# A change to a kernel

A Trainium2 kernel in raw Bass. Each change is traced through the code before it is run; then its result is given, and at the end why.

## The inputs

From the reference program:

~~~python
kernel_name = 'mk_decoder_preln_d1_seqx_r4_8d1f09'
~~~

The reference program's inputs, by name, type and shape:

~~~text
x: float32 [32, 112, 512]
ctx_1024: float32 [32, 375, 256]
mask_BxS2_bf1: bool [32, 375]
L0_attn_Wq: float32 [512, 512]
L0_attn_bq: float32 [512]
L0_attn_Wk: float32 [512, 64]
L0_attn_bk: float32 [64]
L0_attn_Wv: float32 [512, 64]
L0_attn_bv: float32 [64]
L0_attn_Wo: float32 [512, 512]
L0_attn_bo: float32 [512]
L0_xattn_Wq: float32 [512, 2048]
L0_xattn_Wk: float32 [256, 1024]
L0_xattn_Wv: float32 [256, 1024]
L0_xattn_Wo: float32 [2048, 512]
L0_ffn_wg: float32 [512, 8]
L0_ffn_W: float32 [8, 512, 512]
L0_ffn_b: float32 [8, 512]
~~~

## The kernel

This version passes the check below. Parts that the changes do not touch are left out, as marked.

~~~python
from contextlib import ExitStack, contextmanager
import numpy as np
import concourse.bass as bass
from concourse import mybir
F32 = mybir.dt.float32
F32R = mybir.dt.float32r
I32 = mybir.dt.int32
U32 = mybir.dt.uint32
ALU = mybir.AluOpType
ACT = mybir.ActivationFunctionType
AX = mybir.AxisListType
P = 128
HI, LO = 0, 1
PASSES = ((HI, HI), (HI, LO), (LO, HI))
NEG = 1.0e30
class Turn:
    def __init__(self, at, reg=None):
        self.at, self.reg = at, reg
    def count(self, per, more):
        if self.reg is None:
            return self.at * per + more
        return self.reg * per + (self.at * per + more)
    def before(self):
        return Turn(self.at - 1, self.reg)
# ... lines 25 to 32 left out
    def sem(name):
        used.append(nc.alloc_semaphore(name=f"{phase}_{name}"))
        return used[-1]
# ... lines 36 to 38 left out
class Fills:
# ... lines 40 to 54 left out
    def before(self, turn, kinds=None):
# ... lines 56 to 65 left out
    def until(self, turn, fill, kinds=None):
        flat = self.flat(self.which(turn))
        n = flat.index(fill) + 1
        return self.before(turn, kinds) + sum(kinds is None or f[0] in kinds for f in flat[:n])
    def bank(self, turn, fill):
        base = self.before(Turn(1) if turn.reg is not None else turn)
        return (base + self.flat(self.which(turn)).index(fill)) % self.banks
    def free(self, turn, fill):
# ... lines 74 to 82 stand in the diff
    QT, KT = WIN // 2 + R1, WIN // 2 + WIN
    TB = 4
    TURNS = B // TB
    SCALE = float(1.0 / np.sqrt(D))
    EPS = 1e-5
    KQ = [("K", 0)] + [("Q", m) for m in range(KC)]
    HEAD = [[("N", s) for s in range(TB)] + KQ]
# ... lines 90 to 102 left out
    def back(turn, s, n):
        return (turn, s - n) if s >= n else (turn.before(), s - n + TB)
    with ExitStack() as stack:
        def sb(name, shape, dt=F32):
            return stack.enter_context(nc.sbuf_tensor(f"w_{name}", shape, dt))
        sem = stack.enter_context(semaphores(nc, "w"))
# ... lines 109 to 115 left out
        ident = sb("ident", [P, P])
# ... lines 117 to 135 left out
        R = blanks.shape[1]
# ... lines 137 to 144 left out
        ps_t = [bank(f"ps_t{u}") for u in range(2)]
# ... lines 146 to 148 left out
        ident_done, power_ready, zeroed = sem("ident"), sem("power"), sem("zeroed")
# ... lines 150 to 152 left out
        copied = [sem(f"copied{n}") for n in range(len(copies))]
# ... lines 154 to 158 left out
        scores_ready, top_ready, less_ready, exp_ready = sem("scores"), sem("top"), sem("less"), sem("exp")
        total_ready, inv_ready, normed = sem("total"), sem("inv"), sem("normed")
# ... lines 161 to 166 stand in the diff
            for n in range(2):
                stages.append(([(w[n * half * P:(n + 1) * half * P, :].rearrange("(c p) n -> p c n", p=P), None)],
                               [dst[:, a, n * half:(n + 1) * half, :] for a in (HI, LO)], half))
# ... lines 170 to 179 left out
        with nc.Block() as block:
            loop = TURNS - 2
            @block.sync
            def _(sp):
# ... lines 184 to 186 left out
                def load_xa(turn, s, free):
# ... lines 188 to 191 left out
                    sp.dma_start(xa[:, s, :], x[bass.ds(n, 1)].rearrange("a t c -> (a t) c")).then_inc(xa_in[s], 16)
                def load_xr(turn, s):
                    n = row(turn, s)
                    if not (turn.reg is None and turn.at == 0):
                        sp.wait_ge(h2_ready, turn.count(TB, s + 1 - TB))
                        sp.nop(nofuse=True)
# ... lines 198 to 203 stand in the diff
                    if what == "kv":
                        for src, (j, e) in kv_src:
                            at = staged(n, 2 * KC)[:, j * KC:(j + 1) * KC, e * kv:(e + 1) * kv]
                            sp.dma_start(at, src).then_inc(w_in[n % ROOMS], 16)
                    else:
                        sp.dma_start(staged(n, half), what[0][0][0]).then_inc(w_in[n % ROOMS], 16)
# ... lines 210 to 214 left out
                for e in range(2):
                    sp.dma_start(bks[e * kv:(e + 1) * kv, :], bk.rearrange("(p a) -> p a", a=1)).then_inc(b_in, 16)
                    sp.dma_start(bvs[e * kv:(e + 1) * kv, :], bv.rearrange("(p a) -> p a", a=1)).then_inc(b_in, 16)
                sp.dma_start(bos[:], bo.rearrange("(a n) -> a n", a=1).to_broadcast([T, C])).then_inc(b_in, 16)
# ... lines 219 to 221 left out
                def store_x1(turn, s, at, f):
# ... lines 223 to 226 left out
                    sp.dma_start(x1[bass.ds(n, 1)].rearrange("a t c -> (a t) c"), xr[:, s, :]).then_inc(x1_out[s], 16)
                def store_h2(turn, s, at, f):
                    t = turn.count(TB * T, (s - 1) * T)
                    t = sp.snap(t) if turn.reg is not None else t
                    sp.wait_ge(fill_done, fills.until(at, f))
# ... lines 232 to 240 left out
                def turn_of(turn, last=False):
                    for s, fs in enumerate(fills.lists[fills.which(turn)]):
                        if s == 0 and not last:
# ... lines 244 to 251 stand in the diff
                for n in range(rest.shape[0] // P):
                    sp.dma_start(blanks[n * P:(n + 1) * P, :], blank[:]).then_inc(blank_out, 16)
                    sp.dma_start(rest[n * P:(n + 1) * P, :], blank[:, 0:C]).then_inc(blank_out, 16)
# ... lines 255 to 260 stand in the diff
                for s in range(TB):
                    sp.wait_ge(x1_out[s], 16 * TURNS)
                for s in range(2):
                    sp.wait_ge(h2_out[s], 16 * TURNS)
            B_ALL = 16 * (KC + 5)
            @block.gpsimd
            def _(pool):
                make_identity(pool, ident[:], ident_done)
                pool.wait_ge(power_ready, 1)
                def factors(turn, s, mv, rs, nb, mv_ready, ve_ready, pw_ready, rs_ready):
                    par = s % 2
                    pool.wait_ge(mv_ready, turn.count(TB, s + 1))
                    pool.nop(nofuse=True)
                    pool.tensor_scalar(rs[:, par, :], mv[:, par, 1:2], EPS, None, ALU.add).then_inc(ve_ready, 1)
                    pool.wait_ge(ve_ready, turn.count(TB, s + 1))
                    pool.nop(nofuse=True)
                    pool.tensor_tensor(rs[:, par, :], rs[:, par, :], power[0:T, :], ALU.pow).then_inc(pw_ready, 1)
                    pool.wait_ge(pw_ready, turn.count(TB, s + 1))
# ... lines 279 to 284 left out
                    factors(turn, s, mv2, rs2, nb2, mv2_ready, ve2_ready, pw2_ready, rs2_ready)
                def add_bias(turn, s):
# ... lines 287 to 292 stand in the diff
                        pool.nop(nofuse=True)
                        pool.tensor_tensor(probs[0:T, u], probs[0:T, u],
                                           inv[:, u, :].unsqueeze(2).to_broadcast([T, HEADS // 2, WIN]),
                                           ALU.mult).then_inc(normed, 1)
                def turn_of(turn, last=False):
                    first = turn.reg is None and turn.at == 0
                    for s in range(TB):
# ... lines 300 to 303 left out
                        if not last:
                            for n in AHEAD[s][1]:
                                factors1(Turn(turn.at + 1, turn.reg), n)
                        if not (first and s < 1):
# ... lines 308 to 313 stand in the diff
                    factors1(Turn(0), s)
                for a in (HI, LO):
# ... lines 316 to 350 left out
            def _(act):
# ... lines 352 to 355 left out
                def fill(turn, f):
# ... lines 357 to 364 left out
                    if f[0] == "M" and f[1] % 2 and not (turn.reg is None and turn.at == 0):
                        act.wait_ge(h2_out[((f[1] - 3) % TB) // 2], turn.count(16, 0) if f[1] == 3 else turn.count(16, -16))
# ... lines 367 to 378 left out
                def probsT(turn, s):
                    for u in range(2):
                        act.wait_ge(probsT_ready, turn.count(8, 2 * s + u + 1))
# ... lines 382 to 387 stand in the diff
                        act.activation(probs[0:T, u], probs[0:T, u], ACT.Exp, scale=SCALE).then_inc(exp_ready, 1)
                def norm(turn, s, xin, rs, nb, h, rs_ready, free, done):
                    par = s % 2
                    act.wait_ge(rs_ready, turn.count(TB, s + 1))
                    if free is not None:
                        act.wait_ge(fill_ready, free)
                    act.activation(h[0:T, par, :], xin[:, s, :], ACT.Identity, bias=nb[:, par, :], scale=rs[:, par, :]) \
                        .then_inc(done, 1)
# ... lines 396 to 409 left out
                def step(turn, s, fs, kinds):
                    first = turn.reg is None and turn.at == 0
                    if "T" in kinds and not (first and s < 1):
                        probsT(*back(turn, s, 1))
                    if not (first and s < 3):
# ... lines 415 to 420 stand in the diff
                            norm1(Turn(turn.at + 1, turn.reg), n)
                    for f in fs:
# ... lines 423 to 460 left out
                turn_of(Turn(TURNS - 1))
                for s, fs in enumerate(TAIL):
# ... lines 463 to 468 stand in the diff
                    last = dve.memset(qb[:, a, :, :, 0:R0].bitcast(F32), 0.0)
                last.then_inc(zeroed, 1)
                def split(n, what):
                    dve.wait_ge(w_hi, n + 1)
                    if what == "kv":
                        dve.tensor_tensor(wk[:, LO], staged(n, 2 * KC)[:, 0:KC], wk[:, HI].bitcast(F32), ALU.subtract)
                        dve.tensor_tensor(wv[:, LO], staged(n, 2 * KC)[:, KC:2 * KC], wv[:, HI].bitcast(F32),
                                          ALU.subtract).then_inc(w_lo, 1)
# ... lines 477 to 479 left out
                def stats(turn, s, xin, st, mv, st_ready, mv_ready):
                    dve.bn_stats(st[:, s % 2, :], xin[:, s, :]).then_inc(st_ready, 1)
                    dve.wait_ge(st_ready, turn.count(TB, s + 1))
                    dve.nop(nofuse=True)
                    dve.bn_aggr(mv[:, s % 2, :], st[:, s % 2, :]).then_inc(mv_ready, 1)
                def stats1(turn, s):
                    dve.wait_ge(xa_in[s], turn.count(16, 16))
# ... lines 487 to 587 left out
            def _(pe):
# ... lines 589 to 593 left out
                def fill(turn, f):
# ... lines 595 to 624 left out
                    elif kind == "A":
# ... lines 626 to 629 left out
                        rows = out[:, 0:KC * T].rearrange("p (c t) -> p c t", c=KC)
# ... lines 631 to 635 left out
                    else:
                        at, s = back(turn, n, 2)
                        a_turn, a_step = (at, s + 1) if s + 1 < TB else (Turn(at.at + 1, at.reg), 0)
                        pe.wait_ge(fill_done, fills.until(a_turn, ("A", a_step)))
# ... lines 640 to 643 left out
                    last.then_inc(fill_ready, 1)
                def scores(turn, s):
                    if s == 0:
                        pe.wait_ge(fill_done, fills.until(turn.before(), ("Q", KC - 1)))
                    for u in range(2):
                        if not (turn.reg is None and turn.at == 0 and s == 0):
                            pe.wait_ge(less_ready, turn.count(8, 2 * s + u - 1))
                        for m in range(2 * u, 2 * u + 2):
                            last = product(ps_s[u][0:T, (m % 2) * 4 * WIN:(m % 2 + 1) * 4 * WIN],
# ... lines 653 to 659 stand in the diff
                            pe.wait_ge(pT_lo, turn.count(8, 2 * s + u - 1))
                        for c in range(4):
                            last = pe.transpose(ps_t[u][:, c * T:(c + 1) * T],
# ... lines 663 to 665 left out
                def turn_of(turn):
                    first = turn.reg is None and turn.at == 0
                    for s, fs in enumerate(fills.lists[fills.which(turn)]):
# ... lines 669 to 674 stand in the diff
                    fill(Turn(-1), ("N", s))
# ... lines 676 to 682 left out
                turn_of(Turn(TURNS - 1))
                for s, fs in enumerate(TAIL):
                    if s == 0:
# ... lines 686 to 697 stand in the diff
    EPS = 1e-5
    R = result.shape[1]
    MEAN, RSTD, GATE = range(C, C + 3)
    HALVES = 2
    SE = S + S % 2
    CHUNKS = [(k, min(P, SE - k)) for k in range(0, SE, P)]
    NKC = len(CHUNKS)
    WIDE = NKC * P
    T2 = 2 * T
    QUAD = 4
    VRING = NKC + 1
    T4 = QUAD * T
    NB = HALVES * B
    STEPS = NB * G
    TILES = B * T // P
# ... lines 713 to 716 left out
    def last_batch(tile):
        half, k = divmod(tile, TILES)
# ... lines 719 to 725 left out
    def early_fills(i):
        b, g = divmod(i, G)
        return [("K", b + 1, g)] if b + 1 < NB else []
# ... lines 729 to 736 stand in the diff
            out += [("V", b, c) for c in range(1, NKC)]
        out += [("R", t, 0) for t in tiles_at(i - 1)] + [("L", t, 0) for t in tiles_at(i - 3)]
        if b % QUAD == QUAD - 1 and b + 1 < NB:
            out += [("Q", b // QUAD + 1, 2 * g + h) for h in range(2)]
        return out
    def after(i):
# ... lines 743 to 752 stand in the diff
        for back in (1, 0):
            b, g = divmod(i, G)
            b, g = b - back, g + G * back
            if b in TILE_OF:
                out += [(TILE_OF[b], h0, h1) for h0, h1 in ROWS_AT.get(g, [])]
# ... lines 758 to 765 stand in the diff
    PLACE = {f: n for n, f in enumerate(ORDER)}
    assert len(PLACE) == len(ORDER) and sum(f[0] == "L" for f in ORDER) == TILES
    HALVED = {f: n for n, f in enumerate(f for f in ORDER if f[0] not in "RL")}
    BANKS = 2
    def until(f):
        return PLACE[f] + 1
    def halved(f):
        return HALVED[f] + 1
# ... lines 774 to 776 left out
        at = b * T % RING
# ... lines 778 to 797 left out
    def split_all(kind, half):
        return max(SPLIT_NO[(kind, half, n)] for n in range(PIECES[kind])) + 1
    def x_piece(i):
        b, g = divmod(i, G)
# ... lines 802 to 808 stand in the diff
        sem = stack.enter_context(semaphores(nc, "x"))
        wk = sb("wk", [P, 2, CC, G * D], F32R)
        wv = sb("wv", [P, 2, CC, G * D], F32R)
        wq = sb("wq", [P, 2, KC, H * D], F32R)
# ... lines 813 to 825 stand in the diff
        oT = sb("oT", [P, 2, H, RING], F32R)
        probs = sb("probs", [P, 4, WIDE])
        pT = sb("pT", [P, 2, NKC, T2], F32R)
# ... lines 829 to 841 left out
        ps_t = [bank(f"ps_t{h}") for h in range(2)]
        ps_o = bank("ps_o")
        ps_r = bank("ps_r")
        ps_f = [bank(f"ps_f{n}") for n in range(BANKS)]
# ... lines 846 to 853 stand in the diff
        mrow_ready = sem("mrow_ready")
        scores_ready, masked, bias_ready, exp_ready = sem("scores"), sem("masked"), sem("bias_ready"), sem("exp")
        total_ready, inv_ready, normed, probsT_ready = sem("total"), sem("inv_ready"), sem("normed"), sem("probsT")
        pT_hi, pT_lo, pv_ready, o_hi, o_lo = sem("pT_hi"), sem("pT_lo"), sem("pv"), sem("o_hi"), sem("o_lo")
        fill_ready, fill_hi, fill_done = sem("fill_ready"), sem("fill_hi"), sem("fill_done")
# ... lines 859 to 865 left out
        def weight(piece):
            kind, half, n = piece
            return [{"k": lambda: wk[:, a, :, n * D:(n + 1) * D], "v": lambda: wv[:, a, n, :], "q": lambda: wq[:, a, n, :],
                     "o": lambda: wo[:, a, 2 * n:2 * n + 2, :]}[kind]() for a in (HI, LO)]
        def weight_source(piece):
            kind, half, n = piece
# ... lines 872 to 877 left out
            rows = half * H * D + 2 * n * D
# ... lines 879 to 881 left out
        def source(f, b):
            kind, at, n = f
            if kind == "K":
                return b[:, 0:SE], [kT[:, a, n, :] for a in (HI, LO)]
# ... lines 886 to 894 stand in the diff
            @block.sync
            def _(sp):
# ... lines 897 to 921 stand in the diff
                        sp.wait_ge(fill_ready, until(("Q", quad - 1, H - 1)))
                    t = quad * T4 % (B * T)
                    sp.dma_start(xT[:, LO].bitcast(F32), h2T[:, :, t:t + T4].rearrange("c p t -> p c t")) \
                        .then_inc(x_in, 16)
                def load_base(tile):
# ... lines 927 to 930 left out
                    if tile >= TILES + 2:
                        sp.wait_ge(kept[tile % 2], 16 * ((tile - TILES) // 2))
                    sp.dma_start(sums[:, tile % 2, 0:C], tile_rows(base if tile < TILES else mid, tile)) \
                        .then_inc(base_in[tile % 2], 16)
                def store(tile):
                    if tile < TILES:
                        sp.wait_ge(rows_added, tile + 1)
                        sp.dma_start(tile_rows(mid, tile), sums[:, tile % 2, 0:C]).then_inc(stored[tile % 2], 16)
                    else:
                        t = tile - TILES
                        sp.wait_ge(gate_ready, t + 1)
# ... lines 942 to 962 stand in the diff
                    if b % QUAD == 0 and b // QUAD + 1 < NB // QUAD:
                        load_x(b // QUAD + 1)
                    if b == B - 4:
# ... lines 966 to 972 stand in the diff
                        for n in range(PIECES["v"]):
# ... lines 974 to 982 left out
                    if b + 2 < NB:
                        load_mask(b + 2)
                    if b == B - 2:
# ... lines 986 to 995 stand in the diff
                        load_base(TILE_OF[b])
                store(TILE_OF[NB - 2])
                load_base(TILE_OF[NB])
# ... lines 999 to 1029 left out
            def _(act):
                def split(piece):
                    kind, half, n = piece
                    hi, lo = weight(piece)
                    act.wait_ge(w_in[kind, n], 16 * (half + 1))
                    act.activation(hi, lo.bitcast(F32), ACT.Copy).then_inc(w_hi, 1)
                def split_x(quad, c):
                    act.wait_ge(x_in, 16 * (quad + 1))
                    act.activation(xT[:, HI, c], xT[:, LO, c].bitcast(F32), ACT.Copy).then_inc(x_hi, 1)
                def gate_weights(t):
                    act.wait_ge(less_ready, t + 1)
                    act.activation(weight_of[:], logits[:, t, :], ACT.Exp, bias=less[:, 1:2], scale=1.0,
                                   accum_out=sums[:, t % 2, GATE:GATE + 1]).then_inc(weights_ready, 1)
                def fill(f):
                    if f[0] == "L":
                        return
                    act.wait_ge(fill_ready, until(f))
                    if f[0] == "R":
# ... lines 1048 to 1055 stand in the diff
                    for h in range(2):
                        act.wait_ge(probsT_ready, 2 * i + h + 1)
                        if i:
                            act.wait_ge(pv_ready, i)
                        act.activation(pT[:, HI, :, h * T:(h + 1) * T],
                                       ps_t[h][:, 0:NKC * T].rearrange("p (c t) -> p c t", c=NKC),
                                       ACT.Copy).then_inc(pT_hi, 1)
                def out(i):
                    b, g = divmod(i, G)
                    act.wait_ge(pv_ready, i + 1)
                    rows = ps_o[:, 0:T2].rearrange("p (h t) -> p h t", h=2)
# ... lines 1067 to 1069 left out
                def exps(i):
                    for h in range(2):
                        n = 2 * i + h
                        m = n % 4
                        act.wait_ge(bias_ready, n + 1)
                        act.activation(probs[0:T, m, 0:SE], probs[0:T, m, 0:SE], ACT.Exp, bias=bias[:, m:m + 1], scale=SCALE,
# ... lines 1076 to 1091 stand in the diff
                    for f in early_fills(i):
                        fill(f)
# ... lines 1094 to 1110 left out
                for i in TAIL:
                    for f in after(i):
                        fill(f)
                    for t in tiles_at(i - 4):
# ... lines 1115 to 1121 stand in the diff
                def split(piece):
                    hi, lo = weight(piece)
                    dve.wait_ge(w_hi, SPLIT_NO[piece] + 1)
                    dve.tensor_tensor(lo, lo.bitcast(F32), hi.bitcast(F32), ALU.subtract).then_inc(w_lo, 1)
                def split_x(quad, c):
                    dve.wait_ge(x_hi, KC * quad + c + 1)
                    dve.tensor_tensor(xT[:, LO, c], xT[:, LO, c].bitcast(F32), xT[:, HI, c].bitcast(F32),
                                      ALU.subtract).then_inc(x_lo, 1)
# ... lines 1130 to 1185 left out
                def probsT(i):
                    for h in range(2):
                        dve.wait_ge(pT_hi, 2 * i + h + 1)
                        dve.tensor_tensor(pT[:, LO, :, h * T:(h + 1) * T],
                                          ps_t[h][:, 0:NKC * T].rearrange("p (c t) -> p c t", c=NKC),
                                          pT[:, HI, :, h * T:(h + 1) * T].bitcast(F32), ALU.subtract).then_inc(pT_lo, 1)
                def out(i):
                    b, g = divmod(i, G)
                    dve.wait_ge(o_hi, i + 1)
                    rows = ps_o[:, 0:T2].rearrange("p (h t) -> p h t", h=2)
# ... lines 1196 to 1199 left out
                def inverses(i):
                    for h in range(2):
# ... lines 1202 to 1205 left out
                            .then_inc(total_ready, 1)
                        dve.wait_ge(total_ready, n + 1)
# ... lines 1208 to 1223 stand in the diff
                    maxima(i)
                    for t in tiles_at(i - 1):
# ... lines 1226 to 1264 left out
            def _(pe):
                pe.wait_ge(ident_done, 2)
                seen = [0]
                def weights(kind, half, piece=None):
                    n = split_all(kind, half) if piece is None else SPLIT_NO[kind, half, piece] + 1
                    if seen[0] < n:
                        pe.wait_ge(w_lo, n)
                        seen[0] = n
# ... lines 1273 to 1276 left out
                def fill(f):
                    kind, at, n = f
                    if PLACE[f] >= BANKS:
# ... lines 1280 to 1282 left out
                        elif held[0] == "L":
                            pe.wait_ge(logit_kept, held[1] + 1)
# ... lines 1285 to 1297 stand in the diff
                    elif kind == "L":
                        pe.wait_ge(wg_in, 16)
# ... lines 1300 to 1312 stand in the diff
                        weights("v", at // B)
                        k, rows = CHUNKS[n]
                        last = product(out[0:rows, 0:G * D], [(ctxT[:, at % 2, a, c, k:k + rows], wv[:, b_, c, :])
# ... lines 1316 to 1325 left out
                    last.then_inc(fill_ready, 1)
                def rows(tile, h0, h1):
                    if h0 == 0:
                        weights("o", tile // TILES)
                        pe.wait_ge(o_lo, G * (last_batch(tile) + 1) if tile < HALVES * TILES - 1 else STEPS - 2)
# ... lines 1331 to 1352 left out
                def probsT(i):
                    for h in range(2):
                        n = 2 * i + h
                        pe.wait_ge(normed, n + 1)
                        if i:
                            pe.wait_ge(pT_lo, n - 1)
# ... lines 1359 to 1362 left out
                def pv(i):
                    b, g = divmod(i, G)
                    if g == 0:
                        pe.wait_ge(fill_done, halved(("V", b, NKC - 1)))
                    pe.wait_ge(pT_lo, 2 * i + 2)
                    if i:
                        pe.wait_ge(o_lo, i)
                    product(ps_o[:, 0:T2], [(v[0:rows, a, v_slot(b, c), g * D:(g + 1) * D], pT[0:rows, b_, c, :])
# ... lines 1371 to 1377 stand in the diff
                        fill(f)
# ... lines 1379 to 1401 left out
def expert_ffn(nc, B, T, C, x2r, kept, logits, W, b, out):
    N = B * T
    R = x2r.shape[1]
    MEAN, RSTD, GATE = range(C, C + 3)
    KC = C // P
    E = W.shape[0]
    TILES = N // P
    SLOTS = TILES + E - 1
    BF16 = mybir.dt.bfloat16
    U = 7
# ... lines 1412 to 1414 left out
    with ExitStack() as stack:
        def sb(name, shape, dt=F32):
            return stack.enter_context(nc.sbuf_tensor(f"m_{name}", shape, dt))
        def bank(name):
            return stack.enter_context(nc.psum_tensor(f"m_{name}", [P, 512], F32))
        sem = stack.enter_context(semaphores(nc, "m", kept))
# ... lines 1421 to 1423 left out
        rows = sb("rows", [P, U, R])
# ... lines 1425 to 1427 left out
        ident = sb("ident", [P, P])
# ... lines 1429 to 1431 left out
        before = sb("before", [P, E, TILES])
# ... lines 1433 to 1451 left out
        own = sb("own", [P, 1])
# ... lines 1453 to 1459 left out
        ps_t = [bank(f"t{n}") for n in range(2)]
# ... lines 1461 to 1481 left out
        with nc.Block() as block:
# ... lines 1483 to 1551 left out
            def _(dve):
                count = [0]
# ... lines 1554 to 1684 left out
                def transpose(k):
                    pe.wait_ge(h_ready, k + 1)
                    if k == 0:
                        pe.wait_ge(w_lo, UNITS - POOLED)
                        pe.wait_ge(w_pooled, POOLED)
                    if k >= 2:
                        pe.wait_ge(rT_lo, k - 1)
                    for c in range(KC):
                        last = pe.transpose(ps_t[k % 2][:, c * P:(c + 1) * P], h[:, k % 2, c * P:(c + 1) * P], ident[:])
                    last.then_inc(rT_ready, 1)
# ... lines 1695 to 1711 left out
def decoder_block(nc, x, ctx_1024, mask, attn_Wq, attn_bq, attn_Wk, attn_bk, attn_Wv, attn_bv, attn_Wo, attn_bo,
                  xattn_Wq, xattn_Wk, xattn_Wv, xattn_Wo, ffn_wg, ffn_W, ffn_b, out):
    B, T, C = x.shape
    S = ctx_1024.shape[1]
    E = ffn_W.shape[0]
    N = B * T
    def scratch(name, shape):
        return nc.dram_tensor(name, shape, F32, kind="Internal").ap()
    x1 = scratch("x1", [B, T, C])
    h2T = scratch("h2T", [C // P, P, N])
    x1_half = scratch("x1_half", [B, T, C])
    x2r = scratch("x2r", [out.shape[0], C + 3])
    own, copies = [], []
# ... lines 1725 to 1736 stand in the diff
        'L0_attn_bv', 'L0_attn_Wo', 'L0_attn_bo', 'L0_xattn_Wq', 'L0_xattn_Wk', 'L0_xattn_Wv', 'L0_xattn_Wo',
        'L0_ffn_wg', 'L0_ffn_W', 'L0_ffn_b']
_OUTS = [((32 * 112 + 4 * P, 512), 'float32')]
def kernel(**inputs):
# ... lines 1741 to 1750 left out
    for i, (shape, dtype) in enumerate(_OUTS):
# ... lines 1752 to 1756 left out
    B, T, C = inputs['x'].shape
    return got[0][:B * T].reshape(B, T, C)
~~~

## The check

Each version is built for the chip and then run in the instruction-level simulator with its race detector on. The run must end, and the outputs must be finite and agree with the reference within bounds. A version can fail by a data race, a semaphore race, a deadlock, NaN or inf, wrong values, a read of memory that it has not written, or a refusal by the build. The simulator fills memory that was never written with NaN and refuses most reads of bytes that still belong to an earlier tile.

## Change 1, to the kernel above

~~~diff
--- before.py
+++ after.py
@@ -74,9 +74,14 @@
         if turn.reg is None and self.until(turn, fill) <= self.banks:
             return 0
         return self.until(turn, fill) - self.banks
-def window_attention(nc, B, T, x, Wq, bq, Wk, bk, Wv, bv, Wo, bo, x1, h2T, blanks, rest, copies):
+def window_attention(nc, B, T, x, Wq, bq, Wk, bk, Wv, bv, Wo, bo, x1, h2T, blanks, rest, copies, ctx, ctxs,
+                     ctxn, craw, ctxT):
     C = x.shape[2]
     KC = C // P
+    S, CD = ctx.shape[1:]
+    CC, SE = ctxT.shape[3:]
+    CHUNKS = [(k, min(P, SE - k)) for k in range(0, SE, P)]
+    ROT = 2
     WIN, D = 64, 32
     HEADS = C // D
     R0, R1 = WIN, T - WIN
@@ -161,6 +166,9 @@
         probsT_ready, pT_hi, pT_lo = sem("probsT"), sem("pT_hi"), sem("pT_lo")
         biased = sem("biased")
         fill_ready, fill_hi, fill_done = sem("fill_ready"), sem("fill_hi"), sem("fill_done")
+        ctx_padded, ctx_in, ctx_ready, ctx_raw, ctx_lo = (sem("ctx_padded"), sem("ctx_in"), sem("ctx_ready"),
+                                                          sem("ctx_raw"), sem("ctx_lo"))
+        ctx_out = [sem(f"ctx_out{n}") for n in range(2)]
         half = KC // 2
         stages = []
         for w, dst in ((Wq, wq), (Wo, wo)):
@@ -198,6 +206,29 @@
                         sp.wait_ge(x1_out[s], turn.count(16, 0))
                         sp.nop(nofuse=True)
                     sp.dma_start(xr[:, s, :], x[bass.ds(n, 1)].rearrange("a t c -> (a t) c")).then_inc(xr_in[s], 16)
+                def ctx_row(turn, s):
+                    if turn.reg is None:
+                        return (turn.count(TB, s) + ROT) % B
+                    return sp.snap(turn.count(TB, s + ROT))
+                def load_ctx(turn, s):
+                    n = ctx_row(turn, s)
+                    if turn.reg is None and (turn.at, s) == (0, 0):
+                        sp.wait_ge(ctx_padded, 1)
+                    else:
+                        sp.wait_ge(ctx_ready, turn.count(TB, s))
+                        sp.nop(nofuse=True)
+                    whole = S // P * P
+                    sp.dma_start(ctxn[:, 0:S // P, :],
+                                 ctx[bass.ds(n, 1), 0:whole, :].rearrange("a (c p) d -> p (a c) d", p=P)) \
+                        .then_inc(ctx_in, 16)
+                    sp.dma_start(ctxn[0:S - whole, S // P, :], ctx[bass.ds(n, 1), whole:S, :].rearrange("a k d -> (a k) d")) \
+                        .then_inc(ctx_in, 16)
+                def store_ctx(turn, s):
+                    n = ctx_row(turn, s)
+                    sp.wait_ge(ctx_lo, turn.count(TB, s + 1))
+                    sp.nop(nofuse=True)
+                    sp.dma_start(ctxs[bass.ds(n, 1)].rearrange("a p k -> (a p) k"),
+                                 ctxT[:, s % 2].rearrange("p a c s -> p (a c s)").bitcast(F32)).then_inc(ctx_out[s % 2], 16)
                 for s in range(TB):
                     load_xa(Turn(0), s, None)
                 def load_w(n, what):
@@ -244,8 +275,13 @@
                             for n in range(TB):
                                 load_xa(Turn(turn.at + 1, turn.reg), n, turn.count(TB, n + 1))
                         load_xr(turn, s)
+                        if not (turn.reg is None and turn.at == TURNS - 1 and s == TB - 1):
+                            load_ctx(*((turn, s + 1) if s + 1 < TB else (Turn(turn.at + 1, turn.reg), 0)))
+                        if not (turn.reg is None and turn.at == 0 and s == 0):
+                            store_ctx(*back(turn, s, 1))
                         stores(turn, s, fs)
                 sp.wait_ge(blank_made, 1)
+                load_ctx(Turn(0), 0)
                 turn_of(Turn(0))
                 with sp.Fori(0, loop) as j:
                     turn_of(Turn(1, j))
@@ -255,6 +291,10 @@
                 turn_of(Turn(TURNS - 1), last=True)
                 for s, fs in enumerate(TAIL):
                     stores(Turn(TURNS), s, fs)
+                    if s == 0:
+                        store_ctx(Turn(TURNS - 1), TB - 1)
+                for done in ctx_out:
+                    sp.wait_ge(done, 16 * (B // 2))
                 sp.wait_ge(blank_out, 32 * (rest.shape[0] // P))
                 for done in copied:
                     sp.wait_ge(done, 16)
@@ -287,6 +327,11 @@
                     pool.wait_ge(xr_in[s], turn.count(16, 16))
                     pool.nop(nofuse=True)
                     pool.tensor_tensor(xr[:, s, :], xr[:, s, :], bos[:], ALU.add).then_inc(biased, 1)
+                def low_ctx(turn, s):
+                    pool.wait_ge(ctx_raw, turn.count(TB, s + 1))
+                    pool.nop(nofuse=True)
+                    hi, lo = (ctxT[:, s % 2, a].rearrange("p c s -> p (c s)") for a in (HI, LO))
+                    pool.tensor_tensor(lo, craw, hi.bitcast(F32), ALU.subtract).then_inc(ctx_lo, 1)
                 def normalise(turn, s):
                     for u in range(2):
                         pool.wait_ge(inv_ready, turn.count(8, 2 * s + u + 1))
@@ -308,6 +353,7 @@
                             add_bias(*back(turn, s, 1))
                         if not (first and s < 2):
                             factors2(*back(turn, s, 2))
+                        low_ctx(turn, s)
                 for a in (HI, LO):
                     pool.memset(kd[:, a].bitcast(F32), 0.0).then_inc(zeroed, 1)
                 for s in range(TB):
@@ -382,6 +428,17 @@
                         act.activation(pT[:, HI, 4 * u:4 * u + 4, :],
                                        ps_t[u][:, 0:4 * T].rearrange("p (c t) -> p c t", c=4), ACT.Copy) \
                             .then_inc(pT_hi, 1)
+                def copy_ctx(turn, s):
+                    act.wait_ge(ctx_ready, turn.count(TB, s + 1))
+                    if not (turn.reg is None and turn.at == 0 and s < 2):
+                        act.wait_ge(ctx_out[s % 2], turn.count(32, 16 * (s // 2)))
+                    for c in range(CC):
+                        act.activation(ctxT[:, s % 2, HI, c, :], ps_t[c][:, 0:SE], ACT.Copy)
+                    if not (turn.reg is None and turn.at == 0 and s == 0):
+                        act.wait_ge(ctx_lo, turn.count(TB, s))
+                    for c in range(CC):
+                        last = act.activation(craw[:, c * SE:(c + 1) * SE], ps_t[c][:, 0:SE], ACT.Copy)
+                    last.then_inc(ctx_raw, 1)
                 def exps(turn, s):
                     for u in range(2):
                         act.wait_ge(less_ready, turn.count(8, 2 * s + u + 1))
@@ -415,6 +472,7 @@
                         norm2(*back(turn, s, 3))
                     if "S" in kinds:
                         exps(turn, s)
+                        copy_ctx(turn, s)
                     early, late = AHEAD[s] if fills.which(turn) in ("first", "full") else ([], [])
                     if ("A", s) not in fs:
                         for n in early:
@@ -463,6 +521,7 @@
                     step(Turn(TURNS), s, fs, "T" if s == 0 else "")
             @block.vector
             def _(dve):
+                dve.memset(ctxn[P - 32:P, S // P, :], 0.0).then_inc(ctx_padded, 1)
                 dve.memset(power[:], -0.5).then_inc(power_ready, 1)
                 for a in (HI, LO):
                     dve.memset(qa[:, a, :, :, R0:T].bitcast(F32), 0.0)
@@ -653,7 +712,18 @@
                                            [(q[:, a, m, s, :], kd[:, b_, s, w, :])
                                             for w, q in enumerate((qa, qb)) for a, b_ in PASSES])
                         last.then_inc(scores_ready, 1)
+                def context(turn, s):
+                    if not (turn.reg is None and turn.at == 0 and s == 0):
+                        at, back_s = back(turn, s, 1)
+                        pe.wait_ge(pT_lo, at.count(8, 2 * back_s + 2))
+                    pe.wait_ge(ctx_in, turn.count(32 * TB, 32 * (s + 1)))
+                    for n in range(CC):
+                        for c, (k, rows) in enumerate(CHUNKS):
+                            last = pe.transpose(ps_t[n][:, k:k + rows], ctxn[0:rows, c, n * P:(n + 1) * P],
+                                                ident[0:rows, 0:rows])
+                    last.then_inc(ctx_ready, 1)
                 def probsT(turn, s):
+                    pe.wait_ge(ctx_raw, turn.count(TB, s + 1))
                     for u in range(2):
                         pe.wait_ge(normed, turn.count(8, 2 * s + u + 1))
                         if not (turn.reg is None and turn.at == 0 and s == 0):
@@ -669,6 +739,7 @@
                         if not (first and s < 1):
                             probsT(*back(turn, s, 1))
                         scores(turn, s)
+                        context(turn, s)
                         for f in fs:
                             fill(turn, f)
                 for s in range(TB):
@@ -686,12 +757,11 @@
                         probsT(Turn(TURNS - 1), TB - 1)
                     for f in fs:
                         fill(Turn(TURNS), f)
-def cross_attention(nc, B, T, S, h2T, ctx, mask, Wq, Wk, Wv, Wo, wg, base, mid, result, room, sums, kept):
+def cross_attention(nc, B, T, S, h2T, ctxs, ctxT, mask, Wq, Wk, Wv, Wo, wg, base, mid, result, room, sums, kept):
     D = 128
     C = h2T.shape[0] * P
     KC = C // P
-    CD = ctx.shape[2]
-    CC = CD // P
+    CC = ctxT.shape[3]
     G = 4
     H = 2 * G
     E = wg.shape[1]
@@ -729,8 +799,6 @@
     def late_fills(i):
         b, g = divmod(i, G)
         out = []
-        if g == 2 and b + 2 < B:
-            out += [("C", b + 2, 0), ("C", b + 2, 1)]
         if g == 3 and b + 1 < NB:
             out.append(("V", b + 1, 0))
         if g == 1:
@@ -743,10 +811,10 @@
         return [("L", t, 0) for t in tiles_at(i - 3)] + [("R", t, 0) for t in tiles_at(i - 1)]
     def before_transposes(i):
         fs = late_fills(i)
-        return fs if fs and fs[-1][0] in "CRL" else fs[:-1]
+        return fs if fs and fs[-1][0] in "RL" else fs[:-1]
     def behind_transposes(i):
         fs = late_fills(i)
-        return [] if fs and fs[-1][0] in "CRL" else fs[-1:]
+        return [] if fs and fs[-1][0] in "RL" else fs[-1:]
     ROWS_AT = {2: [(0, 3)], 3: [(3, 4)], 4: [(4, 7)], 5: [(7, H)]}
     def row_parts(i):
         out = []
@@ -758,8 +826,7 @@
                 if b == NB - 1 and g == G - 1:
                     out += [(TILE_OF[b], h0, h1) for late in ROWS_AT if late > g for h0, h1 in ROWS_AT[late]]
         return out
-    HEAD = [("C", 0, 0), ("C", 0, 1)] + [("K", 0, g) for g in range(G)] + [("Q", 0, h) for h in range(H)] + \
-           [("C", 1, 0), ("C", 1, 1), ("V", 0, 0)]
+    HEAD = [("K", 0, g) for g in range(G)] + [("Q", 0, h) for h in range(H)] + [("V", 0, 0)]
     TAIL = range(STEPS, STEPS + 7)
     ORDER = HEAD + [f for i in range(STEPS) for f in early_fills(i) + late_fills(i)] + \
             [f for i in TAIL for f in after(i)]
@@ -802,7 +869,6 @@
         if b // QUAD + 1 == NB // QUAD or b % QUAD not in (1, 2) or g not in (1, 2):
             return None
         return b // QUAD + 1, 2 * (b % QUAD - 1) + g - 1
-    ctxs = nc.dram_tensor("x_ctxs", [B, P, 2 * CC * SE], F32, kind="Internal").ap()
     with ExitStack() as stack:
         def sb(name, shape, dt=F32):
             return stack.enter_context(nc.sbuf_tensor(f"x_{name}", shape, dt))
@@ -813,13 +879,11 @@
         wo = sb("wo", [P, 2, H, C], F32R)
         ident = sb("ident", [P, P])
         xT = sb("xT", [P, 2, KC, T4], F32R)
-        ctxn = room[:, 0:NKC * CD].rearrange("p (c d) -> p c d", c=NKC)
         hn = room[:, 0:C]
         hT = room[:, 0:C].rearrange("p (c t) -> p c t", c=KC)
         logits = room[:, C:C + TILES * E].rearrange("p (t e) -> p t e", e=E)
         wgs = room[:, C + TILES * E:C + TILES * E + KC * E].rearrange("p (c e) -> p c e", e=E)
-        assert C + TILES * E + KC * E <= room.shape[1] and NKC * CD <= room.shape[1]
-        ctxT = sb("ctxT", [P, 2, 2, CC, SE], F32R)
+        assert C + TILES * E + KC * E <= room.shape[1]
         kT = sb("kT", [P, 2, G, SE], F32R)
         v = sb("v", [P, 2, VRING, G * D], F32R)
         qT = sb("qT", [P, 2, H, T4], F32R)
@@ -846,8 +910,6 @@
         w_in = {(kind, n): sem(f"w_in_{kind}{n}") for kind in PIECES for n in range(PIECES[kind])}
         w_hi, w_lo = sem("w_hi"), sem("w_lo")
         ident_done, padded = sem("ident_done"), sem("padded")
-        ctx_in = sem("ctx_in")
-        ctx_out = [sem(f"ctx_out{n}") for n in range(2)]
         ctxT_in = [sem(f"ctxT_in{n}") for n in range(2)]
         mask_in = sem("mask_in")
         x_in, x_hi, x_lo = sem("x_in"), sem("x_hi"), sem("x_lo")
@@ -886,9 +948,7 @@
             if kind == "V":
                 rows = CHUNKS[n][1]
                 return b[0:rows, 0:G * D], [v[0:rows, a, v_slot(at, n), :] for a in (HI, LO)]
-            if kind == "Q":
-                return b[:, 0:T4], [qT[:, a, n, :] for a in (HI, LO)]
-            return b[:, 0:SE], [ctxT[:, at % 2, a, n, :] for a in (HI, LO)]
+            return b[:, 0:T4], [qT[:, a, n, :] for a in (HI, LO)]
         def tile_rows(tensor, tile):
             return tensor.rearrange("b t c -> (b t) c")[tile % TILES * P:(tile % TILES + 1) * P, :]
         with nc.Block() as block:
@@ -897,25 +957,13 @@
                 def load_w(piece):
                     kind, half, n = piece
                     sp.dma_start(weight(piece)[LO].bitcast(F32), weight_source(piece)).then_inc(w_in[kind, n], 16)
-                def load_ctx(b):
-                    if b:
-                        sp.wait_ge(fill_ready, until(("C", b - 1, 1)))
-                    whole = S // P * P
-                    sp.dma_start(ctxn[:, 0:S // P, :], ctx[b, 0:whole, :].rearrange("(c p) d -> p c d", p=P)) \
-                        .then_inc(ctx_in, 16)
-                    sp.dma_start(ctxn[0:S - whole, NKC - 1, :], ctx[b, whole:S, :]).then_inc(ctx_in, 16)
                 def load_mask(b):
                     if b:
                         sp.wait_ge(mrow_ready, b)
                     sp.dma_start(mraw[:], mask[b % B:b % B + 1, :].to_broadcast([T, S])).then_inc(mask_in, 16)
-                def keep_ctxT(b):
-                    sp.wait_ge(fill_done, halved(("C", b, 1)))
-                    sp.dma_start(ctxs[b], ctxT[:, b % 2].rearrange("p a c s -> p (a c s)").bitcast(F32)) \
-                        .then_inc(ctx_out[b % 2], 16)
                 def load_ctxT(b):
                     sp.wait_ge(fill_ready, until(("V", b - 2, NKC - 1)))
-                    sp.wait_ge(ctx_out[b % 2], 16 * (B // 2))
-                    sp.dma_start(ctxT[:, b % 2].rearrange("p a c s -> p (a c s)").bitcast(F32), ctxs[b - B]) \
+                    sp.dma_start(ctxT[:, b % 2].rearrange("p a c s -> p (a c s)").bitcast(F32), ctxs[b % B]) \
                         .then_inc(ctxT_in[b % 2], 16)
                 def load_x(quad):
                     if quad:
@@ -942,21 +990,15 @@
                         sp.dma_start(result[t * P:(t + 1) * P, :], sums[:, tile % 2, :]).then_inc(kept[tile % 2], 16)
                 for p in FIRST_SPLITS[0]:
                     load_w(p)
-                sp.wait_ge(padded, 1)
-                load_ctx(0)
                 load_x(0)
                 for p in FIRST_SPLITS[1]:
                     load_w(p)
                 load_mask(0)
-                load_ctx(1)
                 for p in FIRST_SPLITS[2]:
                     load_w(p)
-                keep_ctxT(0)
                 load_mask(1)
                 for n in range(PIECES["o"]):
                     load_w(("o", 0, n))
-                keep_ctxT(1)
-                load_ctx(2)
                 for b in range(NB):
                     if b in TILE_OF and TILE_OF[b] < TILES:
                         load_base(TILE_OF[b])
@@ -966,7 +1008,7 @@
                         sp.wait_ge(fill_ready, until(("Q", B // QUAD - 1, H - 1)))
                         for n in range(PIECES["q"]):
                             load_w(("q", 1, n))
-                    if B <= b + 2 < NB:
+                    if b + 2 < NB:
                         load_ctxT(b + 2)
                     if b == B - 1:
                         sp.wait_ge(fill_ready, until(("V", B - 1, NKC - 1)))
@@ -986,10 +1028,6 @@
                         for n in range(PIECES["k"]):
                             sp.wait_ge(fill_ready, until(("K", B - 1, n)))
                             load_w(("k", 1, n))
-                    if b + 2 < B:
-                        keep_ctxT(b + 2)
-                    if b + 3 < B:
-                        load_ctx(b + 3)
                     if b == B:
                         sp.dma_start(wgs, wg.rearrange("(c p) e -> p c e", p=P)).then_inc(wg_in, 16)
                     if b in TILE_OF and TILE_OF[b] >= TILES:
@@ -1048,8 +1086,6 @@
                         act.activation(hT, ps_f[bank_of(f)][:].rearrange("p (c t) -> p c t", c=KC), ACT.Copy) \
                             .then_inc(hT_ready, 1)
                         return
-                    if f[0] == "C" and f[1] >= 2 and f[2] == 0:
-                        act.wait_ge(ctx_out[f[1] % 2], 16 * (f[1] // 2))
                     src, dst = source(f, ps_f[bank_of(f)])
                     act.activation(dst[HI], src, ACT.Copy).then_inc(fill_hi, 1)
                 def probsT(i):
@@ -1076,16 +1112,16 @@
                                        accum_out=total[:, m:m + 1]).then_inc(exp_ready, 1)
                 for p in FIRST_SPLITS[0]:
                     split(p)
-                for f in HEAD[0:6]:
+                for f in HEAD[0:4]:
                     fill(f)
                 for c in range(KC):
                     split_x(0, c)
                     split(("q", 0, c))
-                for f in HEAD[6:10]:
+                for f in HEAD[4:8]:
                     fill(f)
                 for p in FIRST_SPLITS[2]:
                     split(p)
-                for f in HEAD[10:]:
+                for f in HEAD[8:]:
                     fill(f)
                 for i in range(STEPS):
                     exps(i)
@@ -1115,7 +1151,6 @@
                         gate_weights(t)
             @block.vector
             def _(dve):
-                dve.memset(ctxn[96:P, NKC - 1, :], 0.0).then_inc(padded, 1)
                 dve.memset(power[:], -0.5).then_inc(power_ready, 1)
                 dve.memset(mrow[:, :, S:SE], -NEG)
                 dve.memset(probs[0:T, :, SE:WIDE], 0.0).then_inc(padded, 1)
@@ -1208,16 +1243,16 @@
                         dve.reciprocal(inv[:, m:m + 1], total[:, m:m + 1]).then_inc(inv_ready, 1)
                 for p in FIRST_SPLITS[0]:
                     split(p)
-                for f in HEAD[0:6]:
+                for f in HEAD[0:4]:
                     fill(f)
                 for c in range(KC):
                     split_x(0, c)
                     split(("q", 0, c))
-                for f in HEAD[6:10]:
+                for f in HEAD[4:8]:
                     fill(f)
                 for p in FIRST_SPLITS[2]:
                     split(p)
-                for f in HEAD[10:]:
+                for f in HEAD[8:]:
                     fill(f)
                 mask_row(0)
                 for i in range(STEPS):
@@ -1285,13 +1320,7 @@
                         else:
                             pe.wait_ge(fill_done, halved(held))
                     out = ps_f[bank_of(f)]
-                    if kind == "C":
-                        if n == 0:
-                            pe.wait_ge(ctx_in, 32 * (at + 1))
-                        for c, (k, rows) in enumerate(CHUNKS):
-                            last = pe.transpose(out[:, k:k + rows], ctxn[0:rows, c, n * P:(n + 1) * P],
-                                                ident[0:rows, 0:rows])
-                    elif kind == "R":
+                    if kind == "R":
                         pe.wait_ge(hn_ready, at + 1)
                         for c in range(KC):
                             last = pe.transpose(out[:, c * P:(c + 1) * P], hn[:, c * P:(c + 1) * P], ident[:])
@@ -1300,13 +1329,9 @@
                         pe.wait_ge(hT_ready, at + 1)
                         last = product(out[:, 0:E], [(hT[:, c, :], wgs[:, c, :]) for c in range(KC)])
                     elif kind == "K":
-                        half = at // B
-                        weights("k", half, n)
-                        if n == 0:
-                            if half:
-                                pe.wait_ge(ctxT_in[at % 2], 16 * ((at - B) // 2 + 1))
-                            else:
-                                pe.wait_ge(fill_done, halved(("C", at, 1)))
+                        weights("k", at // B, n)
+                        if n == 0 and at >= 2:
+                            pe.wait_ge(ctxT_in[at % 2], 16 * (at // 2))
                         last = product(out[:, 0:SE], [(wk[:, a, c, n * D:(n + 1) * D], ctxT[:, at % 2, b_, c, :])
                                                       for c in range(CC) for a, b_ in PASSES])
                     elif kind == "V":
@@ -1371,7 +1396,7 @@
                                             for c, (_, rows) in enumerate(CHUNKS) for a, b_ in PASSES]).then_inc(pv_ready, 1)
                 for f in HEAD:
                     fill(f)
-                pe.wait_ge(padded, 2)
+                pe.wait_ge(padded, 1)
                 for i in range(STEPS):
                     scores(i)
                     for f in early_fills(i):
@@ -1725,12 +1750,18 @@
     for name, w in (("wq", xattn_Wq), ("wk", xattn_Wk), ("wv", xattn_Wv), ("wo", xattn_Wo)):
         own.append(scratch(f"own_{name}", list(w.shape)))
         copies.append((own[-1], w))
-    window_attention(nc, B, T, x, attn_Wq, attn_bq, attn_Wk, attn_bk, attn_Wv, attn_bv, attn_Wo, attn_bo, x1, h2T,
-                     x2r[N:], out[N:], copies)
+    CC = ctx_1024.shape[2] // P
+    SE = S + S % 2
+    ctxs = scratch("ctxs", [B, P, 2 * CC * SE])
     with nc.sbuf_tensor("room", [P, C + N // P * E + C // P * E], F32) as room, \
             nc.sbuf_tensor("sums", [P, 2, C + 3], F32) as sums:
-        kept = [nc.alloc_semaphore(name=f"kept{n}") for n in range(2)]
-        cross_attention(nc, B, T, S, h2T, ctx_1024, mask, *own, ffn_wg, x1, x1_half, x2r, room, sums, kept)
+        with nc.sbuf_tensor("ctxT", [P, 2, 2, CC, SE], F32R) as ctxT:
+            ctxn = room[:, 0:-(-S // P) * CC * P].rearrange("p (c d) -> p c d", d=CC * P)
+            craw = sums[:].rearrange("p a c -> p (a c)")[:, 0:CC * SE]
+            window_attention(nc, B, T, x, attn_Wq, attn_bq, attn_Wk, attn_bk, attn_Wv, attn_bv, attn_Wo, attn_bo, x1, h2T,
+                             x2r[N:], out[N:], copies, ctx_1024, ctxs, ctxn, craw, ctxT)
+            kept = [nc.alloc_semaphore(name=f"kept{n}") for n in range(2)]
+            cross_attention(nc, B, T, S, h2T, ctxs, ctxT, mask, *own, ffn_wg, x1, x1_half, x2r, room, sums, kept)
         logits = room[:, C:C + N // P * E].rearrange("p (t e) -> p t e", e=E)
         expert_ffn(nc, B, T, C, x2r, kept, logits, ffn_W, ffn_b, out)
 _INS = ['x', 'ctx_1024', 'mask_BxS2_bf1', 'L0_attn_Wq', 'L0_attn_bq', 'L0_attn_Wk', 'L0_attn_bk', 'L0_attn_Wv',
~~~

### Trace

1. The hunks, in diff order.
- Signature: `window_attention` gains `ctx, ctxs, ctxn, craw, ctxT`; `S, CD, CC, SE, CHUNKS, ROT = 2`.
- Semaphores: `ctx_padded, ctx_in, ctx_ready, ctx_raw, ctx_lo`, two `ctx_out`.
- SP: `load_ctx` (DRAM to `ctxn`), `store_ctx` (`ctxT` to `ctxs`), placed per step, tail waits.
- Pool: `low_ctx`. ACT: `copy_ctx`, reading `ps_t`. DVE: pad memset. PE: `context` into `ps_t`, one extra wait in `probsT`.
- Cross phase: all `"C"` fills, `load_ctx` and `keep_ctxT` go; `ctxT` comes from outside; `HEAD` slices, `padded` counts and K waits are renumbered.
- `decoder_block`: `room`, `sums`, `ctxT` now live over the window phase; `ctxn` lies in `room`, `craw` in `sums`.

2. Shapes. The inputs are B=32, T=112, C=512, so TURNS=8 with TB=4. The old order had fills `("C", b, 0)` and `("C", b, 1)`, so CC=2, which matches `ps_t[c]` over two banks. K fills already put `SE` columns in one bank, so SE is at most 512. Then `craw` needs at most 1024 of the 2*515=1030 floats of `sums`. The removed assert `NKC * CD <= room.shape[1]` held for the same `room` size, so `ctxn` fits. Total SBUF of the window phase cannot be formed, because most of its tensors are left out; the addition from `ctxT` is at most 16 KiB per partition, with `sums` about 4 KiB and `room` beside them.

3. Is the pad row written before it is transposed? `dve.memset(ctxn[P - 32:P, S // P, :], 0.0)` is the first DVE instruction, and `load_ctx(Turn(0), 0)` waits `ctx_padded` 1 before its DMAs write over part of it. Row S is never loaded, so the zero stays. The old memset covered partitions 96 to 127 of the same chunk.

4. `ctx_in` counts. Two DMAs add 32 per load. PE waits 32*(4*turn+s+1): (0,0) 32, (0,1) 64, turn 3 step 2 480, (7,3) 1024. The Trainium skill warns that two DMAs in flight on one semaphore can fill an intermediate count. Here the wait is for the sum of both, and the next load waits `ctx_ready` at `turn.count(TB, s)`, which PE raises after its `ctx_in` wait. No later increment can help an earlier wait.

5. Who else uses `ps_t`? PE at step s runs `probsT(s-1)`, `scores(s)`, `context(s)`. `context` waits `pT_lo` at 2*(s-1)+2 plus 8 per turn, so both DVE readers of the previous probabilities are done, and DVE waits for `pT_hi`, so ACT is done too. The next PE write is `probsT(s)`, which now begins with `pe.wait_ge(ctx_raw, turn.count(TB, s + 1))`, raised by the last ACT read. At (0,0) there is no earlier probability transpose. Bank conflicts are thus shut out on both sides.

6. `craw` and `ctxT` reuse. ACT writes HI slot s%2 after `ctx_out[s % 2]` reaches 32*turn+16*(s//2): at (0,2) 16, (1,0) 32, (7,3) 240. These are all the earlier stores of that parity, and the next one cannot be issued before this copy. ACT then waits `ctx_lo` 4*turn+s before rewriting `craw`, so Pool's previous read is over. Pool waits `ctx_raw`, after ACT's `ctx_out` wait, so its LO write is covered too. HI has no increment of its own, but ACT is strict FIFO by the Trainium skill's ScalarE queue rule and the increment sits on the later `craw` copy; that a FIFO's last increment covers earlier writes is already relied on in `split`, where only the `wv` write increments. `store_ctx` waits `ctx_lo`.

7. Can these waits close a cycle? ACT `copy_ctx(s)` needs store s-2, which SP issues in step s-1 after `load_ctx(s)`, whose wait is `context(s-1)`, earlier on PE. SP reaches that point after stores of step s-2, whose fills PE has already issued. ACT also needs Pool `low_ctx(s-1)`, the end of Pool step s-1; its `factors2(s-3)` is what `norm2(s-3)` in ACT step s already required. `exps(s)` is ahead of `copy_ctx(s)`, so the DVE and Pool work on probabilities s is not held by it. DVE's step order is left out; if it put fills of step s ahead of its `pT_lo(s-1)`, PE would stall, but nothing printed shows that.

8. Rows and loop ends. Fori j=0..5 is turns 1..6. The largest register row is `load_ctx(Turn(2, 5), 0)`: 28+2=30, below 32. Static turn 7 gives 30, 31, 0, 1. The store at j=0, s=0 is turn 0 step 3, row 5, equal to the row loaded statically: 3+2. The last load is skipped at (7,3); the tail stores it after `ctx_lo` 32. Each parity stores 16 times, so `16 * (B // 2)`=256 is met. `"T"` tail steps call no `copy_ctx`, and the 32 increments match `probsT`'s last wait.

9. Hand-over. Rows 0 and 1 are the final contents of slots 0 and 1, because ROT is 2. Are both complete before the cross phase reads them? SP's final waits on `ctx_out` follow `ctx_lo` 32, and the phases are separate Blocks.

10. Cross phase. K waits `16 * (at // 2)` for at>=2: at=2 16, at=3 16, at=32 256; loads for slot 0 up to at=32 are 2,4,...,32, sixteen. `load_ctxT(b + 2)` waits the last V of b, which follows K of b in PE order, so the slot is free. SP issues it in iteration b, and K(b+2) runs in b+1. Waits lost with C: the DRAM write-before-read, now closed by step 9; `ctxn` sharing `room` with `hn`, whose use is now in the earlier phase. `HEAD` is 4 K, 8 Q, 1 V; slices 0:4, 4:8, 8: agree on ACT and DVE. `padded` now rises once and PE waits 1.

11. Operands. Pool subtracts SBUF from SBUF with no PSUM operand; LO is `craw` minus rounded HI, the old split. PE transposes have in `[rows, P]`, out `[P, rows]`. The views `"a (c p) d -> p (a c) d"` and `"a k d -> (a k) d"` merge a size-1 axis whose stride does not match; whether the library takes it is not printed, though a size-1 axis carries no address.

12. Weighing. No printed line leaves an access unordered or a count wrong. The riskiest new access is `context` writing `ps_t` between two uses for probabilities, closed by its `pT_lo` wait in front and `probsT`'s `ctx_raw` wait behind. Residual risk is SBUF room in the window phase and the unseen DVE order. The forecast is a pass.

Verdict before the run: it passes the check (chance of passing: 77 in 100).

### Result

The version passed the check. It also gave the right result on a Trainium2 chip.

## Why change 1 passed

A near version failed with a data race:

~~~text
RaceCondition: Serialization hazard (Pool instruction with Q7 core 6 writing SBUF partitions 96-111 then Pool instruction with Q7 core 0 writing SBUF partitions 96-111): the earlier instruction is Pool instruction #7 and engine Pool is only synchronized with Pool instructions through #5 when the current instruction issues; two Q7 cores both reading, or both writing, the same 16 SBUF partitions at the same time can corrupt data and hang the Pool engine (seen on trn2 hardware). Make the Pool engine wait for the earlier instruction's completion before it issues the current one.
Earlier instruction:
[cut]
~~~

From that version to this one:

~~~diff
--- before.py
+++ after.py
@@ -307,5 +307,4 @@
             def _(pool):
                 make_identity(pool, ident[:], ident_done)
-                pool.memset(ctxn[P - 32:P, S // P, :], 0.0).then_inc(ctx_padded, 1)
                 pool.wait_ge(power_ready, 1)
                 def factors(turn, s, mv, rs, nb, mv_ready, ve_ready, pw_ready, rs_ready):
@@ -523,4 +522,5 @@
             @block.vector
             def _(dve):
+                dve.memset(ctxn[P - 32:P, S // P, :], 0.0).then_inc(ctx_padded, 1)
                 dve.memset(power[:], -0.5).then_inc(power_ready, 1)
                 for a in (HI, LO):
~~~

The place that could most easily have broken is the zero padding of `ctxn`. It holds because the write is `dve.memset(ctxn[P - 32:P, S // P, :], 0.0).then_inc(ctx_padded, 1)` on the vector queue, with SP's `sp.wait_ge(ctx_padded, 1)` before the first load.

The near version issued that memset on Pool directly after `make_identity(pool, ident[:], ident_done)`. Its operand starts at partition 96, so Q7 core 0 writes partitions 96-111. The message has core 6 writing the same partitions in Pool instruction #7, with Pool synchronized only through #5. Core 6 on 96-111 fits an operand starting at 0, so #7 is likely inside `make_identity` and the later one is the memset; the message is cut before naming the pair.

The deciding rule comes from the message: two Q7 cores writing the same 16 partitions need a completion wait between the instructions. That Pool order is no barrier between cores is also stated by the Trainium skill. The printed Pool operands left, `low_ctx` among them, start at partition 0, so each core keeps its own partitions.

For the PSUM sharing, `context` waits `pT_lo` and `probsT` waits `ctx_raw`.

The trace in hindsight. Step 5 decided the forecast: `pT_lo` in front of `context` and `ctx_raw` behind it guard `ps_t`. Step 3 closed the pad's write before its load, but no step asked which engine may write partitions 96 to 127 behind `make_identity`; that is where the near version broke. The counts recompute: 480, 1024, 240, row 30 and 256 all stand.

Open doubts rested on what is not printed: SBUF room in step 2, DVE order in step 7, and the merged size-1 axis in step 11. The build and runs settle that it fits, that the views are accepted and that no hang occurred.

To carry over. When a small memset starting at a partition other than 0 is added on Pool next to operations starting at 0, check which Q7 cores write the same 16 partitions and whether a completion wait, or another engine, separates them.
